# A change to a kernel

A Trainium2 kernel in raw Bass. Each change is traced through the code before it is run; then its result is given, and at the end why.

## The inputs

From the reference program:

~~~python
kernel_name = 'mk_conv_attn_hybrid_d2_conv_nhwc256_r4_64897f'
~~~

The reference program's inputs, by name, type and shape:

~~~text
x: float32 [8, 16, 16, 64]
L0_conv_dw_w: float32 [3, 3, 1, 64]
L0_conv_dw_b: float32 [64]
L0_conv_om_w: float32 [64, 216]
L0_conv_om_b: float32 [216]
L0_conv_vp_w: float32 [64, 64]
L0_conv_vp_b: float32 [64]
L0_conv_op_w: float32 [64, 64]
L1_attn_Wq: float32 [64, 64]
L1_attn_bq: float32 [64]
L1_attn_Wk: float32 [64, 64]
L1_attn_bk: float32 [64]
L1_attn_Wv: float32 [64, 64]
L1_attn_bv: float32 [64]
L1_ffn_gate_w: float32 [64, 16]
L1_ffn_gate_b: float32 [16]
L1_ffn_w1: float32 [16, 64, 128]
L1_ffn_w2: float32 [16, 64, 128]
L1_ffn_w3: float32 [16, 128, 64]
~~~

## The kernel

This version passes the check below. Parts that the changes do not touch are left out, as marked.

~~~python
from contextlib import ExitStack
import concourse.bass as bass
from concourse import mybir
F32 = mybir.dt.float32
F32R = mybir.dt.float32r
BF16 = mybir.dt.bfloat16
I32 = mybir.dt.int32
U32 = mybir.dt.uint32
ALU = mybir.AluOpType
ACT = mybir.ActivationFunctionType
AX_X = mybir.AxisListType.X
P = 128
IMAGES, H, W, C = 8, 16, 16, 64
PIX = H * W
TT = IMAGES * PIX // P
TPI = PIX // P
GROUPS = 8
GC = C // GROUPS
TAPS = 9
OFFSETS = 2 * TAPS
OMJ = 3 * TAPS
DUO = 2
DUOS = GROUPS // DUO
QUADS = 4
SLABS = IMAGES // 2
SELS = 9
ROWS = 120
BANK = 512
PAIRS = (TAPS + 1) // 2
BATCHES = TAPS
WPI = 2 * BATCHES
TRING, PROD, LAG = 3, 4, 1
EXPERTS, HIDDEN = 16, 128
SCALE = float(C) ** -0.5
GN_EPS, LN_EPS = 1e-5, 1e-5
COUPLES = IMAGES // 2
CAP = IMAGES * PIX
DEAD = EXPERTS * CAP
ROW = C + 2
STEPS = (2 * CAP - EXPERTS) // P + EXPERTS
BLANK = 16 * ROW
BLANKS = 9
def positive(value):
    return not isinstance(value, int) or value > 0
def count(eng, value):
    return value if isinstance(value, int) else eng.snap(value)
def spread(ap, dim, n):
    ap = ap.unsqueeze(dim)
    return ap.broadcast_to([n if k == dim else size for k, size in enumerate(ap.shape)])
KEEP = {"pair": P, "fold": 2 * 32, "rows": DUO, "vp_w": 2 * C, "vp_bias": 2 * DUO * GC, "op_w": C, "dw": TAPS,
        "dw_bias": 1, "om_b": QUADS, "kernel_at": QUADS}
START = {"om_w": QUADS * P, "sel": SELS * P, "grid": QUADS * PIX}
KEEP_COLS, START_COLS = sum(KEEP.values()), sum(START.values())
def columns(pack):
    ends, end = [], 0
    for width in pack.values():
        ends.append(slice(end, end + width))
        end += width
    return ends
def conv_stage(nc, d, t_tok, pack, pack_in, slots, blank_in):
    with ExitStack() as ctx:
        def sb(name, shape, dt=F32, where=ctx):
            return where.enter_context(nc.sbuf_tensor(name, shape, dt))
        def sem(name):
            return ctx.enter_context(nc.semaphore(name))
# ... lines 66 to 110 left out
        ps_t = [ctx.enter_context(nc.psum_tensor(f"ps_t{i}", [P, 2, BANK], F32)) for i in range(TRING)]
        ps_d = ctx.enter_context(nc.psum_tensor("ps_d", [P, BANK], F32))
        ps_m = ctx.enter_context(nc.psum_tensor("ps_m", [P, BANK], F32))
# ... lines 114 to 152 left out
        Y, X, M = 0, 1, 2
        REPS = [(Y, 0), (M, 0), (Y, 1), (M, 1), (X, 0), (Y, 2), (M, 2), (Y, 3), (M, 3), (Y, 4), (M, 4),
                (X, 1), (X, 2), (X, 3)]
        JOBS = [("om", 0), ("om", 1), ("v", 0)] + [("rep", r) for r in range(len(REPS))]
        JOBS.insert(2 * LAG + 1, ("out", 0))
        RESIDUAL_AT = 2 * LAG + 1
        TAPS_AT = (4, 5, 7, 8, 10, 11, 13, 14, 16)
        XV_AT = 6
        FIRST = [(Y, 0), (M, 0), (X, 0), (Y, 1), (M, 1), (X, 1), (Y, 2),
                 (M, 2), (X, 2), (Y, 3), (M, 3), (X, 3), (M, 4), (Y, 4)]
        BY_ACT = [job for job in FIRST if job[0] == Y or job == (X, 3)]
        BY_DVE = [job for job in FIRST if job not in BY_ACT]
        TURNED = 2
        FIRST_B = PAIRS - TURNED
        def first_bank(r):
            return ps_m[:, :] if r % 7 == 6 else ps_t[r % 7 // 2][:, r % 7 % 2, :]
        def outs(n, r):
            return len(REPS) * n + r - len(BY_DVE)
        def pair_taps(k):
            return slice(2 * k, min(2 * k + 2, TAPS))
        def product(w, par):
            return prod[(WPI * par + w) % PROD]
        block = ctx.enter_context(nc.Block())
        @block.sync
        def _(sp):
            sp.dma_start(x_turned[:, :, :, :].rearrange("p s y x -> p (s y x)"), d["x_turned"]).then_inc(x_in, 16)
            sp.dma_start(keep[:, :], d["keep"]).then_inc(keep_in, 16)
            sp.dma_start(start[:, :], d["start"]).then_inc(start_in, 16)
            sp.dma_start(t_tok[:, :, :], xview).then_inc(tokens_in, 16)
            sp.dma_start(pack[:, :], d["attention"]).then_inc(pack_in, 16)
            def blank_slots(first, last):
                view = slots[0:DEAD, :].rearrange("(p r) c -> p (r c)", p=P).rearrange("p (j a b) -> p j a b", a=2, b=BLANK)
                for j in range(first, last):
                    sp.dma_start(view[:, j, :, :], spread(blank[:, :], 1, 2)).then_inc(blank_in, 16)
            def fill(n, par):
                used = count(sp, WPI * (n - 1))
                if positive(used):
                    sp.wait_ge(weighted, used)
                for k in range(PAIRS):
                    sp.wait_ge(a_done, PAIRS * n + k + 1)
                    for m in range(DUOS):
                        src = a[32 * m:32 * m + 32, pair_taps(k), :]
                        sp.dma_start(a_rep[par][:, m, pair_taps(k), :],
                                     src.unsqueeze(1).broadcast_to([32, 4, src.shape[1], PIX]))\
                          .then_inc(a_filled[k][m // 2], 16)
            sp.wait_ge(blanked, 1)
            blank_slots(0, 3)
            fill(0, 0)
            blank_slots(3, 5)
            fill(1, 1)
            blank_slots(5, 8)
            sp.dma_start(slots[DEAD:DEAD + P, :], blank[:, 0:ROW]).then_inc(blank_in, 16)
            with sp.Fori(1, IMAGES // 2) as it:
                for par in range(2):
                    fill(2 * it + par, par)
# ... lines 208 to 227 left out
            def values(n, slab):
                if positive(n):
                    pe.wait_ge(om_copied, 2 * n + 2)
                pe.wait_ge(xv_ready, slab + 1)
                for y in range(H):
                    for m in range(DUOS):
                        mm = pe.matmul(ps_m[32 * m:32 * m + 32, 32 * y:32 * y + 32],
                                       xv[:, y, :, :].rearrange("p r x -> p (r x)"),
                                       vp_w[:, :, 16 * m:16 * m + 16], start=True, stop=True)
                mm.then_inc(v_ps, 1)
            def output(i, free_sem, free):
                pe.wait_ge(d_copied, i + 1)
                pe.wait_ge(free_sem, free)
                for t in range(TPI):
                    for h in range(2):
                        mm = pe.matmul(ps_m[:, t * C:(t + 1) * C],
                                       d_sb[:, h * PIX + t * P:h * PIX + (t + 1) * P], op_w,
                                       start=h == 0, stop=h == 1)
                mm.then_inc(out_ps, 1)
            def spread_out(kind, k, bank):
                if k < PAIRS - 1:
                    parts = [(k, 2 * kind), (k, 2 * kind + 1)]
                else:
                    parts = [(0, 6), (1, 7)] if kind == Y else [(2, 8)]
                for s, (q, which) in enumerate(parts):
                    mm = pe.matmul(bank[:, s * PIX:(s + 1) * PIX], sel[:, which, :], om_r[:, q, :],
                                   start=True, stop=True)
                mm.then_inc(rep_ps, 1)
# ... lines 256 to 271 left out
            def replicate(r, n, free_sem, free):
                kind, k = REPS[r]
                pe.wait_ge(free_sem, free)
                if r in (0, 5):
                    pe.wait_ge(om_low, 2 * n + (1 if r == 0 else 2))
                spread_out(kind, k, ps_m[:, :])
            def emptied(t):
                for r in (7 + 2 * t, 8 + 2 * t):
                    if FIRST[r] in BY_ACT:
                        pe.wait_ge(rep_out, BY_ACT.index(FIRST[r]) + 1)
                    else:
                        pe.wait_ge(first_out, BY_DVE.index(FIRST[r]) + 1)
# ... lines 284 to 329 left out
            def freed(s, n):
                kind, r = JOBS[s]
                if kind == "om":
                    return om_copied, 2 * n + r + 1
                return rep_out, outs(n, r + 1)
            def ahead_of(s, n, slab, par, out):
                kind, r = JOBS[s - 1]
                if kind == "out":
                    return (t_done, n - 1) if out else ahead_of(s - 1, n, slab, par, out)
                if kind == "v":
                    return (v_done, slab + 1) if par else ahead_of(s - 1, n, slab, par, out)
                return freed(s - 1, n)
# ... lines 342 to 396 left out
            def values_in(s):
                act.wait_ge(xn_ready, s + 1)
                if positive(s):
                    act.wait_ge(v_ps, s)
                act.activation(xv[:, :, :, :], spread(inner(s), 2, DUO), ACT.Copy).then_inc(xv_ready, 1)
            def copy_offsets(half, n):
                act.wait_ge(om_ps, 2 * n + half + 1)
                if positive(2 * n + half - 1):
                    act.wait_ge(om_low, 2 * n + half - 1)
                bank = ps_m[:, :] if positive(n) else ps_t[0][:, half, :]
                for q in range(2):
                    op = act.activation(om_f[0:ROWS, 2 * half + q, :], bank[0:ROWS, q * PIX:(q + 1) * PIX],
                                        ACT.Identity, bias=om_bias[0:ROWS, 2 * half + q:2 * half + q + 1])
                op.then_inc(om_copied, 1)
            def high_offsets(half, n):
                act.wait_ge(om_copied, 2 * n + half + 1)
                if positive(len(REPS) * n):
                    act.wait_ge(rep_ps, len(REPS) * n)
                act.activation(om_r[0:ROWS, 2 * half:2 * half + 2, :], om_f[0:ROWS, 2 * half:2 * half + 2, :],
                               ACT.Copy).then_inc(om_high, 1)
# ... lines 417 to 438 left out
            def hat(r, n, par):
                kind, k = REPS[r]
                act.wait_ge(rep_out, outs(n, r + 1))
                for dst, done in ((a, a_hat), (b[par], b_done))[kind:(2 if k == PAIRS - 1 else kind + 1)]:
                    v = dst[:, pair_taps(k), :]
                    act.activation(v, v, ACT.Relu, bias=1.0, scale=-1.0).then_inc(done, 1)
            def copy_d(i):
                act.wait_ge(reduced, BATCHES * (i + 1))
                if positive(i):
                    act.wait_ge(out_ps, i)
                act.activation(d_sb[:, :], ps_d[:, :], ACT.Copy).then_inc(d_copied, 1)
# ... lines 450 to 470 left out
            def reps(n, npar, slab):
                for r, (kind, k) in enumerate(REPS):
                    copy_rep(r, n, npar)
                    if r and REPS[r - 1][0] != M:
                        hat(r - 1, n, npar)
                    if r == XV_AT and slab is not None:
                        values_in(slab)
                hat(len(REPS) - 1, n, npar)
# ... lines 479 to 552 left out
            def v_out(slab):
                dve.wait_ge(v_ps, slab + 1)
                if positive(2 * slab):
                    dve.wait_ge(vt_ready, 2 * slab)
                dve.tensor_tensor(v_sb[:, :, :, :, :].rearrange("p y h j c -> p y (h j c)"),
                                  ps_m[:, :].rearrange("p (y c) -> p y c", y=H),
                                  spread(vp_bias, 1, H), ALU.add).then_inc(v_done, 1)
# ... lines 560 to 576 left out
            def residual(i):
                if isinstance(i, int) and i == 0:
                    dve.wait_ge(tokens_in, 16)
                dve.wait_ge(out_ps, i + 1)
                t = t_tok[:, bass.ds(TPI * i, TPI), :].rearrange("p t c -> p (t c)")
                dve.tensor_tensor(t, ps_m[:, 0:TPI * C], t, ALU.add).then_inc(t_done, 1)
            def image(i, par, slab, at_slab, made):
                for w in range(WPI):
                    weight(w, i, par)
                    if par and made and w == 2:
                        v_out(at_slab)
                    if w == RESIDUAL_AT and not (isinstance(i, int) and i == 0):
                        residual(i - 1)
                    if slab is not None and w in TAPS_AT:
                        tap_step(TAPS_AT.index(w), slab)
# ... lines 592 to 594 left out
            def first_out_mask(k):
                dve.wait_ge(rep_ps, FIRST.index((M, k)) + 1)
                if k > 1:
                    dve.wait_ge(a_done, k - 1)
                wide = 2 if k < PAIRS - 1 else 1
                sign = -1.0 if k < TURNED else 1.0
                dve.tensor_scalar(mask[k % 2][:, 0:wide, :].rearrange("p t x -> p (t x)"),
                                  first_bank(FIRST.index((M, k)))[:, 0:wide * PIX], sign, None, ALU.mult)\
                   .then_inc(first_out, 1)
            def first_abs(k):
                dve.wait_ge(rep_ps, FIRST.index((X, k)) + 1)
                dve.tensor_scalar(b[0][:, pair_taps(k), :].rearrange("p t x -> p (t x)").bitcast(I32),
                                  first_bank(FIRST.index((X, k))).bitcast(I32), 0x7FFFFFFF, None, ALU.bitwise_and)\
                   .then_inc(first_out, 1)
            def first_turn(k):
                dve.wait_ge(first_out, BY_DVE.index((X, k)) + 1)
                v = b[0][:, pair_taps(k), :]
                dve.tensor_scalar(v, v, 1.0, 1.0, ALU.min, ALU.subtract).then_inc(first_hat, 1)
            for k in range(PAIRS):
                first_out_mask(k)
                if (X, k) in BY_DVE:
                    first_abs(k)
                if k < TURNED:
                    first_turn(k)
            image(0, 0, 1, None, True)
            image(1, 1, None, 1, True)
            with dve.Fori(1, IMAGES // 2 - 1) as it:
                image(2 * it, 0, it + 1, None, True)
                image(2 * it + 1, 1, None, it + 1, True)
            image(IMAGES - 2, 0, None, None, True)
            image(IMAGES - 1, 1, None, None, False)
            residual(IMAGES - 1)
        @block.gpsimd
        def _(pool):
            pool.memset(minus_half[:, :], -0.5).then_inc(zeroed, 1)
            pool.memset(xpad[:, :, :, :], 0.0).then_inc(zeroed, 1)
            pool.memset(blank[:, :], 1.0).then_inc(blanked, 1)
            pool.wait_ge(zeroed, 2)
            pool.wait_ge(gn_steps, 5)
            pool.tensor_tensor(grstd[:, :], gvar_eps[:, :], minus_half[:, :], ALU.pow).then_inc(gn_pow, 1)
            def low_offsets(half, n):
                if half == 0 and positive(n):
                    pool.wait_ge(a_done, PAIRS * n)
                pool.wait_ge(om_high, 2 * n + half + 1)
                q = slice(2 * half, 2 * half + 2)
                pool.tensor_tensor(om_r[64:ROWS, q, :], om_f[64:ROWS, q, :], om_r[64:ROWS, q, :].bitcast(F32),
                                   ALU.subtract).then_inc(om_low, 1)
            def tables(n, par, slab):
                pool.wait_ge(keep_in, 16)
                pool.wait_ge(om_low, 2 * n + 2)
                pool.wait_ge(v_done, slab + 1)
                if positive(WPI * (n - 1)):
                    pool.wait_ge(sampled, WPI * (n - 1))
                for j in range(DUO):
                    op = pool.tensor_tensor(vt[par][:, :, j, :, :].rearrange("p h y c -> p y h c"),
                                            v_sb[:, :, par, j, :].rearrange("p y (h c) -> p y h c", h=2),
                                            spread(spread(spread(rows[:, j], 1, H), 2, 2), 3, 4), ALU.mult)
                op.then_inc(vt_ready, 1)
            def masked(k, n, par):
                pool.wait_ge(a_hat, PAIRS * n + k + 1)
                if isinstance(n, int) and n == 0:
                    pool.wait_ge(first_out, BY_DVE.index((M, k)) + 1)
                v = a[:, pair_taps(k), :]
                wide = 2 if k < PAIRS - 1 else 1
                pool.tensor_tensor(v, v, mask[(PAIRS * par + k) % 2][:, 0:wide, :], ALU.mult).then_inc(a_done, 1)
            def image(n, par, slab):
                low_offsets(0, n)
                low_offsets(1, n)
                tables(n, par, slab)
                for k in range(PAIRS):
                    masked(k, n, par)
            image(0, 0, 0)
            image(1, 1, 0)
            image(2, 0, 1)
            with pool.Fori(1, IMAGES // 2 - 1) as it:
                image(2 * it + 1, 1, it)
                image(2 * it + 2, 0, it + 1)
            image(IMAGES - 1, 1, SLABS - 1)
ATTENTION = {"q_w": P, "k_w": P, "v_w": P, "v_bias": P, "gate_w": 2 * EXPERTS, "gate_bias": EXPERTS, "ident": P,
             "ones": P, "before": P, "q_bias": 1, "k_bias": 1, "expert_row": EXPERTS, "expert_at": EXPERTS,
             "step_at": 1, "step_row": 1}
ATTENTION_COLS = sum(ATTENTION.values())
def token_stage(nc, d, out, t_tok, pack, pack_in, rows, parts, blank_in):
    K = 2 * TPI
    RING, WRING = 12, 6
    LOADS = 4
    CHUNKS = 2 * COUPLES
    HALF = K // 2
    LN_STEPS = 2 * K + 1
    GATE_STEPS = 2 * K + 3
    with ExitStack() as ctx:
        def sb(name, shape, dt=F32):
            return ctx.enter_context(nc.sbuf_tensor(name, shape, dt))
        def ps(name):
            return ctx.enter_context(nc.psum_tensor(name, [P, 2, BANK], F32))
        def sem(name):
            return ctx.enter_context(nc.semaphore(name))
        two = range(2)
        at = {n: pack[:, cols] for n, cols in zip(ATTENTION, columns(ATTENTION))}
        ident, ones, q_bias, k_bias = at["ident"], at["ones"], at["q_bias"], at["k_bias"]
        minus_half = sb("minus_half2", [P, K])
        stats = [sb(f"ln_stats{s}", [P, K, 6]) for s in two]
        moments = [sb(f"ln_moments{s}", [P, COUPLES, K, 2]) for s in two]
        var_eps = [sb(f"ln_var{s}", [P, COUPLES, K]) for s in two]
        rstd = [sb(f"ln_rstd{s}", [P, COUPLES, K]) for s in two]
        normed = [sb(f"ln_out{s}", [P, TPI, 2, C]) for s in two]
        xt = [sb(f"xt{s}", [P, TPI * P]) for s in two]
        q_s = sb("q_s", [P, PIX])
        k_s = sb("k_s", [P, PIX])
        v_sb = [sb(f"v_tok{b}", [P, TPI, 2, C + 1]) for b in two]
        top = sb("score_max", [P, K])
        ntop = sb("score_nmax", [P, K])
        prob = sb("prob", [P, 2, TPI, PIX])
        prob_t = sb("prob_t", [P, 2, TPI, PIX])
        rsum = sb("prob_rsum", [P, K])
        logit = sb("logit", [P, K, EXPERTS])
        top8 = sb("top8", [P, K, 8])
        idx8 = sb("idx8", [P, K, 8], U32)
        gap = sb("gap", [P, K])
        gap_exp = sb("gap_exp", [P, K])
        gap_sum = sb("gap_sum", [P, K])
        chosen = sb("chosen", [P, K, 2])
        hot = sb("hot", [P, K, 2, EXPERTS])
        hots = sb("hots", [P, K, EXPERTS])
        tally = sb("tally", [P, COUPLES, EXPERTS])
        pick = sb("pick", [P, K, 2, EXPERTS])
        slot_f = sb("slot_f", [P, K, 2])
        slot_at = sb("slot_at", [P, TT, 2], I32)
        stage = sb("stage", [P, TT, 2, ROW])
        full = sb("full", [P, EXPERTS], I32)
        tiles = sb("tiles", [P, EXPERTS], I32)
        flat = sb("flat", [P, EXPERTS])
        ends = sb("ends", [P, EXPERTS])
        skip = sb("skip", [P, EXPERTS])
        past = sb("past", [P, EXPERTS])
        skipped = sb("skipped", [P, EXPERTS])
        sums = sb("sums", [P, 2])
        cols = sb("cols", [P, 2])
        table = sb("table", [2, P], I32)
        x_in = [sb(f"x_in{b}", [P, C + ROW]) for b in range(RING)]
        w_in = [sb(f"w_in{b}", [P, HIDDEN + C]) for b in range(WRING)]
        xs = [sb(f"xs{b}", [P, P]) for b in two]
        gated = [sb(f"gated{b}", [P, P]) for b in two]
        hidden = [sb(f"hidden{b}", [P, P]) for b in two]
        y_sb = [sb(f"y_sb{b}", [P, C]) for b in range(RING)]
        both = [sb(f"both{b}", [P, HALF, 2, C]) for b in range(CHUNKS)]
        added = [sb(f"added{b}", [P, HALF, C]) for b in range(CHUNKS)]
        bank_xv, bank_s, bank_p, bank_go = ps("ps_xv"), ps("ps_s"), ps("ps_p"), ps("ps_go")
        ps_x = [bank_xv[:, 0, 0:PIX], bank_go[:, 0, 0:PIX]]
        ps_qk = bank_xv[:, 0, :].rearrange("p (w x) -> p w x", w=2)
        ps_v = bank_xv[:, 1, 0:2 * P]
        ps_c = bank_xv[:, 1, 0:EXPERTS]
        ps_tab = bank_xv[0:2, 1, P:2 * P]
        ps_s = bank_s[:, :, :].rearrange("p i (t x) -> p i t x", t=TPI)
        ps_p = bank_p[:, :, :].rearrange("p i (k x) -> p i k x", k=TPI)
        ps_g = bank_go[:, 0, 0:K * EXPERTS]
        ps_r = bank_go[:, 0, K * EXPERTS:2 * K * EXPERTS]
        ps_o = bank_go[:, 1, 0:K * (C + 1)].rearrange("p (k c) -> p k c", k=K)
        ps_xt = [bank_xv[:, b, 0:P] for b in two]
        ps_h1 = [bank_s[:, b, 0:P] for b in two]
        ps_h2 = [bank_p[:, b, 0:P] for b in two]
        ps_y = [bank_go[:, b, 0:C] for b in two]
        cleared = sem("cleared2")
        ln_stat = [sem(f"ln_stat{s}") for s in two]
        ln_pow = [sem(f"ln_pow{s}") for s in two]
        ln_done = [sem(f"ln_done{s}") for s in two]
        x_ps = [sem(f"x_ps{s}") for s in two]
        x_done = [sem(f"x_done{s}") for s in two]
        qk_ps = sem("qk_ps")
        v_ps = sem("v_ps2")
        q_done = sem("q_done")
        k_done = sem("k_done")
        v_done = sem("v_done2")
        s_ps = sem("s_ps")
        max_step = sem("max_step")
        exp_done = sem("exp_done")
        p_ps = sem("p_ps")
        p_done = sem("p_done")
        o_ps = sem("o_ps")
        rsum_done = sem("rsum_done")
        res_done = sem("res_done")
        g_ps = sem("g_ps")
        g_step = sem("g_step")
        gap_done = sem("gap_done")
        gap_expd = sem("gap_expd")
        hots_done = sem("hots_done")
        tallied = sem("tallied")
        r_ps = sem("r_ps")
        pick_step = sem("pick_step")
        slot_step = sem("slot_step")
        slot_done = sem("slot_done")
        share_step = sem("share_step")
        share_done = sem("share_done")
        staged = sem("staged")
        placed = sem("placed")
        c_ps = sem("c_ps")
        tab_step = sem("tab_step")
        cols_done = sem("cols_done")
        tab_ps = sem("tab_ps")
        tab_done = sem("tab_done")
        x_here = [sem(f"x_here{b}") for b in range(RING)]
        w_here = [sem(f"w_here{b}") for b in range(WRING)]
        sent = [sem(f"sent{b}") for b in range(RING)]
        xt_ps = sem("xt_ps")
        xs_done = sem("xs_done")
        h_ps = sem("h_ps")
        silu_done = sem("silu_done")
        hidden_done = sem("hidden_done")
        y_ps = sem("y_ps")
        y_done = sem("y_done")
        both_in = [sem(f"both_in{b}") for b in range(CHUNKS)]
        sum_done = sem("sum_done")
        finished = sem("finished")
        stored = sem("stored")
        out_view = out.rearrange("n h w c -> (n h w) c").rearrange("(t p) c -> p t c", p=P)
        parts_view = parts.rearrange("(t p w) c -> p t w c", p=P, w=2)
        w_rows = d["experts"]
        def table_values(eng, line, s, most):
            ahead = min(LOADS, STEPS - s)
            return nc.values_load_multi_w_load_instructions(
                table[line:line + 1, s:s + ahead], engines=(eng.engine,), min_val=0, max_val=most,
                skip_runtime_bounds_check_because="the table's entries are clamped where they are made")[1]
        def uses(s):
            return s // RING + 1
        block = ctx.enter_context(nc.Block())
        @block.sync
        def _(sp):
            sp.wait_ge(tab_done, 1)
            sp.wait_ge(placed, 16 * 2 * TT)
            for s in range(STEPS):
                b = s % RING
                if s % LOADS == 0:
                    at_rows = table_values(sp, 0, s, DEAD)
                row = at_rows[s % LOADS]
                if positive(s - RING + 1):
                    sp.wait_ge(sent[b], 16 * (uses(s) - 1))
                sp.dma_start(x_in[b][:, 0:C], rows[bass.ds(row, P), 0:C]).then_inc(x_here[b], 16)
                sp.dma_start(x_in[b][:, C:C + ROW], rows[bass.ds(row, P), :]).then_inc(x_here[b], 16)
            for b in range(RING):
                sp.wait_ge(sent[b], 16 * ((STEPS - 1 - b) // RING + 1))
            for c in range(0, CHUNKS, 2):
                sp.dma_start(both[c][:, :, :, :], parts_view[:, HALF * c:HALF * (c + 1), :, :]).then_inc(both_in[c], 16)
            for c in range(0, CHUNKS, 2):
                sp.wait_ge(finished, c + 1)
                sp.dma_start(out_view[:, HALF * c:HALF * (c + 1), :], t_tok[:, HALF * c:HALF * (c + 1), :])\
                  .then_inc(stored, 16)
            sp.wait_ge(stored, 16 * CHUNKS)
        @block.vector
        def _(dve):
            def ln_stats(s, q):
                if s:
                    dve.wait_ge(res_done, q + 1)
                for k in range(K):
                    dve.bn_stats(stats[s][:, k, :], t_tok[:, K * q + k, :]).then_inc(ln_stat[s], 1)
            def ln_moments(s, q):
                dve.wait_ge(ln_stat[s], LN_STEPS * q + K)
                for k in range(K):
                    dve.bn_aggr(moments[s][:, q, k, :], stats[s][:, k, :]).then_inc(ln_stat[s], 1)
            def ln_variance(s, q):
                dve.wait_ge(ln_stat[s], LN_STEPS * q + 2 * K)
                dve.tensor_scalar(var_eps[s][:, q, :], moments[s][:, q, :, 1], LN_EPS, None, ALU.add)\
                   .then_inc(ln_stat[s], 1)
            def ln_apply(s, q):
                dve.wait_ge(ln_pow[s], q + 1)
                if positive(q):
                    dve.wait_ge(x_ps[s], q)
                    if s:
                        dve.wait_ge(staged, 2 * q)
                for k in range(K):
                    i, t = divmod(k, TPI)
                    op = dve.tensor_scalar(normed[s][:, t, i, :], t_tok[:, K * q + k, :], moments[s][:, q, k, 0:1],
                                           rstd[s][:, q, k:k + 1], ALU.subtract, ALU.mult)
                op.then_inc(ln_done[s], 1)
            def score_max(q):
                dve.wait_ge(s_ps, q + 1)
                dve.tensor_reduce(top[:, :], bank_s[:, :, :].rearrange("p i (t x) -> p (i t) x", t=TPI), AX_X, ALU.max)\
                   .then_inc(max_step, 1)
            def score_negate(q):
                dve.wait_ge(max_step, 2 * q + 1)
                if positive(q):
                    dve.wait_ge(exp_done, K * q)
                dve.tensor_scalar(ntop[:, :], top[:, :], -SCALE, None, ALU.mult).then_inc(max_step, 1)
            def invert_sums(q):
                dve.wait_ge(o_ps, q + 1)
                dve.reciprocal(rsum[:, :], ps_o[:, :, C]).then_inc(rsum_done, 1)
            def add_values(q):
                dve.wait_ge(rsum_done, q + 1)
                for k in range(K):
                    tokens = t_tok[:, K * q + k, :]
                    op = dve.scalar_tensor_tensor(out=tokens, in0=ps_o[:, k, 0:C], scalar=rsum[:, k:k + 1], in1=tokens,
                                                  op0=ALU.mult, op1=ALU.add)
                op.then_inc(res_done, 1)
            def gate_logits(q):
                dve.wait_ge(g_ps, q + 1)
                dve.tensor_tensor(logit[:, :, :].rearrange("p (i t) e -> p i t e", i=2),
                                  ps_g.rearrange("p (t i e) -> p i t e", t=TPI, i=2),
                                  spread(spread(at["gate_bias"], 1, TPI), 1, 2), ALU.add).then_inc(g_step, 1)
            def top_largest(q):
                dve.wait_ge(g_step, GATE_STEPS * q + 1)
                for k in range(K):
                    dve.max(top8[:, k, :], logit[:, k, :]).then_inc(g_step, 1)
            def top_index(q):
                dve.wait_ge(g_step, GATE_STEPS * q + 1 + K)
                if positive(q):
                    dve.wait_ge(gap_expd, q)
                dve.tensor_tensor(gap[:, :], top8[:, :, 1], top8[:, :, 0], ALU.subtract).then_inc(gap_done, 1)
                for k in range(K):
                    dve.max_index(idx8[:, k, :], top8[:, k, :], logit[:, k, :]).then_inc(g_step, 1)
# ... lines 903 to 915 left out
            def top_slot(q):
                dve.wait_ge(r_ps, q + 1)
                dve.tensor_tensor(pick[:, :, :, :], hot[:, :, :, :],
                                  spread(ps_r.rearrange("p (k e) -> p k e", k=K), 2, 2), ALU.mult).then_inc(pick_step, 1)
                dve.wait_ge(pick_step, q + 1)
                dve.tensor_reduce(slot_f[:, :, :], pick[:, :, :, :], AX_X, ALU.add).then_inc(slot_step, 1)
                dve.wait_ge(slot_step, q + 1)
                dve.tensor_copy(slot_at[:, K * q:K * (q + 1), :], slot_f[:, :, :]).then_inc(slot_done, 1)
            def top_share(q):
                dve.wait_ge(gap_expd, q + 1)
                dve.tensor_scalar(gap_sum[:, :], gap_exp[:, :], 1.0, None, ALU.add).then_inc(share_step, 1)
                dve.wait_ge(share_step, 2 * q + 1)
                first = stage[:, K * q:K * (q + 1), 0, C]
                dve.reciprocal(first, gap_sum[:, :]).then_inc(share_step, 1)
                dve.wait_ge(share_step, 2 * q + 2)
                dve.tensor_tensor(stage[:, K * q:K * (q + 1), 1, C], gap_exp[:, :], first, ALU.mult)\
                   .then_inc(share_done, 1)
# ... lines 933 to 957 left out
            def keep_x(s):
                dve.wait_ge(xt_ps, s + 1)
                if positive(s - 1):
                    dve.wait_ge(h_ps, s - 1)
                dve.tensor_copy(xs[s % 2][:, :], ps_xt[s % 2]).then_inc(xs_done, 1)
            def hide(s):
                dve.wait_ge(silu_done, s + 1)
                if positive(s - 1):
                    dve.wait_ge(y_ps, s - 1)
                dve.tensor_tensor(hidden[s % 2][:, :], ps_h2[s % 2], gated[s % 2][:, :], ALU.mult).then_inc(hidden_done, 1)
            def finish(q):
                dve.wait_ge(both_in[q], 16)
                dve.tensor_tensor(added[q][:, :, :], both[q][:, :, 0, :], both[q][:, :, 1, :], ALU.add).then_inc(sum_done, 1)
                dve.wait_ge(sum_done, q + 1)
                tokens = t_tok[:, HALF * q:HALF * (q + 1), :]
                dve.tensor_tensor(tokens, added[q][:, :, :], tokens, ALU.add).then_inc(finished, 1)
            def ln(s, q):
                ln_stats(s, q)
                ln_moments(s, q)
                ln_variance(s, q)
            def largest(q):
                score_max(q)
                score_negate(q)
            def residual(q):
                invert_sums(q)
                add_values(q)
            def choose(q):
                gate_logits(q)
                top_largest(q)
                top_index(q)
                top_hot(q)
            def place(q):
                top_slot(q)
                top_share(q)
            dve.wait_ge(pack_in, 16)
            ln(0, 0)
            ln(0, 1)
            ln_apply(0, 0)
            ln(0, 2)
            ln_apply(0, 1)
            ln(0, 3)
            largest(0)
            ln_apply(0, 2)
            residual(0)
            ln(1, 0)
            largest(1)
            ln_apply(1, 0)
            ln_apply(0, 3)
            choose(0)
            residual(1)
            ln(1, 1)
            largest(2)
            ln_apply(1, 1)
            place(0)
            choose(1)
            residual(2)
            ln(1, 2)
            largest(3)
            ln_apply(1, 2)
            place(1)
            choose(2)
            residual(3)
            ln(1, 3)
            place(2)
            ln_apply(1, 3)
            choose(3)
            place(3)
            step_table()
            keep_x(0)
            keep_x(1)
            hide(0)
            for s in range(STEPS):
                if s + 2 < STEPS:
                    keep_x(s + 2)
                if s + 1 < STEPS:
                    hide(s + 1)
            for c in range(CHUNKS):
                finish(c)
        @block.gpsimd
        def _(pool):
            pool.memset(minus_half[:, :], -0.5).then_inc(cleared, 1)
            for b in two:
                pool.memset(v_sb[b][:, :, :, C:C + 1], 1.0).then_inc(cleared, 1)
            pool.iota(stage[:, :, :, C + 1:C + 2].bitcast(I32), [[2 * P, TT], [1, 2]], base=0, channel_multiplier=2)\
                .then_inc(cleared, 1)
            pool.wait_ge(cleared, 4)
            def power(s, q):
                pool.wait_ge(ln_stat[s], LN_STEPS * (q + 1))
                pool.tensor_tensor(rstd[s][:, q, :], var_eps[s][:, q, :], minus_half[:, :], ALU.pow)\
                    .then_inc(ln_pow[s], 1)
            def place(q, half):
                pool.wait_ge(staged, 2 * (q + 1))
                pool.wait_ge(blank_in, 16 * BLANKS)
                pool.wait_ge(slot_done, q + 1)
                pool.wait_ge(share_done, q + 1)
                for k in range(K * q + HALF * half, K * q + HALF * (half + 1)):
                    for w in two:
                        pool.indirect_dma_start(
                            out=rows[:, :], out_offset=bass.IndirectOffsetOnAxis(ap=slot_at[:, k, w:w + 1], axis=0),
                            in_=stage[:, k, w, :], in_offset=None)\
                            .then_inc(placed, 16)
            def send(s):
                b = s % RING
                pool.wait_ge(y_done, s + 1)
                pool.indirect_dma_start(
                    out=parts[:, :],
                    out_offset=bass.IndirectOffsetOnAxis(ap=x_in[b][:, C + ROW - 1:C + ROW].bitcast(I32), axis=0),
                    in_=y_sb[b][:, :], in_offset=None, bounds_check=last_part, oob_is_err=False)\
                    .then_inc(sent[b], 16)
            for q in range(COUPLES):
                power(0, q)
            power(1, 0)
            power(1, 1)
            place(0, 0)
            power(1, 2)
            place(0, 1)
            place(1, 0)
            power(1, 3)
            place(1, 1)
            for q in (2, 3):
                for half in two:
                    place(q, half)
            last_part = pool.snap(2 * TT * P - 1)
            for s in range(STEPS):
                send(s)
        @block.scalar
        def _(act):
            act.wait_ge(pack_in, 16)
            def turned(s, q):
                act.wait_ge(x_ps[s], q + 1)
                if positive(q):
                    act.wait_ge(g_ps if s else v_ps, q)
                act.activation(xt[s][:, :], ps_x[s], ACT.Copy).then_inc(x_done[s], 1)
            def copy_qk(q):
                act.wait_ge(qk_ps, q + 1)
                if positive(q):
                    act.wait_ge(s_ps, q)
                act.activation(q_s[:, :], ps_qk[:, 0, :], ACT.Identity, bias=q_bias).then_inc(q_done, 1)
                act.activation(k_s[:, :], ps_qk[:, 1, :], ACT.Identity, bias=k_bias).then_inc(k_done, 1)
            def copy_v(q):
                act.wait_ge(v_ps, q + 1)
                act.wait_ge(cleared, 4)
                if positive(q - 1):
                    act.wait_ge(o_ps, q - 1)
                act.activation(v_sb[q % 2][:, :, :, 0:C], ps_v.rearrange("p (t i c) -> p t i c", t=TPI, i=2), ACT.Copy)\
                   .then_inc(v_done, 1)
            def exps(q, i):
                act.wait_ge(max_step, 2 * q + 2)
                if positive(q):
                    act.wait_ge(p_ps, 2 * q)
                for t in range(TPI):
                    k = TPI * i + t
                    act.activation(prob[:, i, t, :], ps_s[:, i, t, :], ACT.Exp, bias=ntop[:, k:k + 1], scale=SCALE)\
                       .then_inc(exp_done, 1)
            def copy_p(q, i):
                act.wait_ge(p_ps, 2 * q + i + 1)
                if positive(q):
                    act.wait_ge(o_ps, q)
                act.activation(prob_t[:, i, :, :], ps_p[:, i, :, :], ACT.Copy).then_inc(p_done, 1)
            def keep(q):
                act.wait_ge(ln_done[1], q + 1)
                for i in two:
                    k = K * q + TPI * i
                    act.activation(stage[:, k:k + TPI, :, 0:C], spread(normed[1][:, :, i, :], 2, 2), ACT.Copy)\
                       .then_inc(staged, 1)
            def gap_exps(q):
                act.wait_ge(gap_done, q + 1)
                if positive(q):
                    act.wait_ge(share_done, q)
                act.activation(gap_exp[:, :], gap[:, :], ACT.Exp).then_inc(gap_expd, 1)
            expert_rows = []
            def weights_in(s):
                b = s % WRING
                if s == 0:
                    act.wait_ge(tab_done, 1)
                if s % LOADS == 0:
                    expert_rows.extend(table_values(act, 1, s, (EXPERTS - 1) * P))
                if positive(s - WRING + 1):
                    act.wait_ge(y_ps, s - WRING + 1)
                act.dma_start(w_in[b][:, :], w_rows[bass.ds(expert_rows[s], P), :]).then_inc(w_here[b], 16)
            def silu(s):
                act.wait_ge(h_ps, s + 1)
                if positive(s - 1):
                    act.wait_ge(hidden_done, s - 1)
                act.activation(gated[s % 2][:, :], ps_h1[s % 2], ACT.Silu).then_inc(silu_done, 1)
            def shared(s):
                b = s % RING
                act.wait_ge(y_ps, s + 1)
                if positive(s - RING + 1):
                    act.wait_ge(sent[b], 16 * (uses(s) - 1))
                act.activation(y_sb[b][:, :], ps_y[s % 2], ACT.Copy, scale=x_in[b][:, C + ROW - 2:C + ROW - 1])\
                   .then_inc(y_done, 1)
            def weights(q):
                exps(q, 0)
                exps(q, 1)
            def turned_weights(q):
                copy_p(q, 0)
                copy_p(q, 1)
# ... lines 1156 to 1205 left out
        def _(pe):
            pe.wait_ge(pack_in, 16)
            def turn(s, q):
                pe.wait_ge(ln_done[s], q + 1)
                if positive(q):
                    pe.wait_ge(pick_step if s else k_done, q)
                for t in range(TPI):
                    mm = pe.transpose(ps_x[s][:, t * P:(t + 1) * P],
                                      normed[s][:, t, :, :].rearrange("p i c -> p (i c)"), ident)
                mm.then_inc(x_ps[s], 1)
            def project_qk(q):
                pe.wait_ge(x_done[0], q + 1)
                for c, n in enumerate(("q_w", "k_w")):
                    mm = pe.matmul(ps_qk[:, c, :], at[n], xt[0][:, :], start=True, stop=True)
                mm.then_inc(qk_ps, 1)
            def project_v(q):
                if positive(q):
                    pe.wait_ge(v_done, q)
                for t in range(TPI):
                    pe.matmul(ps_v[:, t * P:(t + 1) * P], xt[0][:, t * P:(t + 1) * P], at["v_w"], start=True, stop=False)
                    mm = pe.matmul(ps_v[:, t * P:(t + 1) * P], ones, at["v_bias"], start=False, stop=True)
                mm.then_inc(v_ps, 1)
            def scores(q):
                pe.wait_ge(q_done, q + 1)
                pe.wait_ge(k_done, q + 1)
                if positive(q):
                    pe.wait_ge(exp_done, K * q)
                for t in range(TPI):
                    for i in two:
                        h = slice(64 * i, 64 * i + 64)
                        mm = pe.matmul(ps_s[:, i, t, :], q_s[h, t * P:(t + 1) * P], k_s[h, :], start=True, stop=True)
                mm.then_inc(s_ps, 1)
            def turn_p(q):
                for i in two:
                    pe.wait_ge(exp_done, K * q + TPI * (i + 1))
                    if positive(2 * (q - 1) + i + 1):
                        pe.wait_ge(p_done, 2 * (q - 1) + i + 1)
                    for t in range(TPI):
                        for k in range(TPI):
                            mm = pe.transpose(ps_p[:, i, k, t * P:(t + 1) * P], prob[:, i, t, k * P:(k + 1) * P], ident)
                    mm.then_inc(p_ps, 1)
            def values(q):
                pe.wait_ge(v_done, q + 1)
                if positive(q):
                    pe.wait_ge(res_done, q)
                for i in two:
                    pe.wait_ge(p_done, 2 * q + i + 1)
                    for t in range(TPI):
                        for k in range(TPI):
                            mm = pe.matmul(ps_o[:, TPI * i + t, :], prob_t[:, i, k, t * P:(t + 1) * P],
                                           v_sb[q % 2][:, k, i, :], start=k == 0, stop=k == TPI - 1)
                mm.then_inc(o_ps, 1)
            def gate_product(q):
                pe.wait_ge(x_done[1], q + 1)
                for t in range(TPI):
                    mm = pe.matmul(ps_g[:, 2 * EXPERTS * t:2 * EXPERTS * (t + 1)], xt[1][:, t * P:(t + 1) * P],
                                   at["gate_w"], start=True, stop=True)
                mm.then_inc(g_ps, 1)
            def rank(q):
                pe.wait_ge(hots_done, q + 1)
                pe.matmul(ps_r, at["before"], hots[:, :, :].rearrange("p k e -> p (k e)"), start=True, stop=False)
                for k in range(K - 1):
                    pe.matmul(ps_r[:, EXPERTS * (k + 1):], ones, spread(hots[:, k, :], 1, K - 1 - k),
                              start=False, stop=False)
                if positive(q):
                    pe.wait_ge(tallied, q)
                for c in range(q):
                    pe.matmul(ps_r, ones, spread(tally[:, c, :], 1, K), start=False, stop=False)
                pe.matmul(ps_r, ones, spread(at["expert_row"], 1, K), start=False, stop=True).then_inc(r_ps, 1)
            def counts():
                pe.wait_ge(tallied, COUPLES)
                pe.wait_ge(v_done, COUPLES)
                for c in range(COUPLES):
                    mm = pe.matmul(ps_c, ones, tally[:, c, :], start=c == 0, stop=c == COUPLES - 1)
                mm.then_inc(c_ps, 1)
                pe.wait_ge(cols_done, 2)
                pe.matmul(ps_tab, cols[:, :], ident, start=True, stop=True).then_inc(tab_ps, 1)
            def turn_in(s):
                b = s % RING
                pe.wait_ge(x_here[b], 32 * uses(s))
                if positive(s - 1):
                    pe.wait_ge(xs_done, s - 1)
                pe.transpose(ps_xt[s % 2], x_in[b][:, 0:2 * C], ident).then_inc(xt_ps, 1)
            def products(s):
                b = s % WRING
                pe.wait_ge(xs_done, s + 1)
                pe.wait_ge(w_here[b], 16 * (s // WRING + 1))
                if positive(s - 1):
                    pe.wait_ge(hidden_done, s - 1)
                pe.matmul(ps_h1[s % 2], w_in[b][0:C, 0:HIDDEN], xs[s % 2][0:C, :], start=True, stop=True)
                pe.matmul(ps_h2[s % 2], w_in[b][C:P, 0:HIDDEN], xs[s % 2][C:P, :], start=True, stop=True)\
                  .then_inc(h_ps, 1)
            def output(s):
                b = s % WRING
                pe.wait_ge(hidden_done, s + 1)
                if positive(s - 1):
                    pe.wait_ge(y_done, s - 1)
                pe.matmul(ps_y[s % 2], hidden[s % 2][:, :], w_in[b][:, HIDDEN:HIDDEN + C], start=True, stop=True)\
                  .then_inc(y_ps, 1)
            turn(0, 0)
            project_qk(0)
            project_v(0)
            scores(0)
            turn(0, 1)
            project_qk(1)
            turn_p(0)
            values(0)
            scores(1)
            project_v(1)
            turn(0, 2)
            project_qk(2)
            turn(1, 0)
            project_v(2)
            turn_p(1)
            gate_product(0)
            values(1)
            scores(2)
            rank(0)
            turn(0, 3)
            project_qk(3)
            project_v(3)
            turn(1, 1)
            turn_p(2)
            gate_product(1)
            values(2)
            scores(3)
            rank(1)
            turn(1, 2)
            turn_p(3)
            gate_product(2)
            values(3)
            rank(2)
            turn(1, 3)
            gate_product(3)
            rank(3)
            counts()
            turn_in(0)
            turn_in(1)
            products(0)
            for s in range(STEPS):
                if s + 2 < STEPS:
                    turn_in(s + 2)
                if s + 1 < STEPS:
                    products(s + 1)
                output(s)
def shape_arrays(np):
    ident = np.eye(P, dtype=np.float32)
    pair = np.zeros((P, P), np.float32)
    for r in range(P):
        pair[r, r] = pair[r, r ^ 1] = 0.5
    fold = np.zeros((P, 2, 32), np.float32)
    for r in range(P):
        for h in range(2):
            fold[r, h, GC * h + 4 * (r // 64) + r % 4] = 1.0
    rows = (np.arange(P)[:, None] // 16 % DUO == np.arange(DUO)).astype(np.float32)
    sel = np.zeros((P, SELS, P), np.float32)
    at = np.arange(P)
    for which in range(SELS):
        for part in (0, 64):
            sel[part + 8 * min(which, 6) + at // 16, which, at] = 1.0
        if which in (0, 1, 6):
            sel[ROWS, which], sel[ROWS + 1, which] = -(at % 16), 1.0
        if which in (2, 3, 7):
            sel[ROWS, which], sel[ROWS + 2, which] = -(at % 16), 1.0
    grid = np.zeros((P, QUADS, H, W), np.float32)
    grid[ROWS] = 1.0
    grid[ROWS + 1] = np.arange(H)[:, None]
    grid[ROWS + 2] = np.arange(W)[None, :]
    kernel_at = np.zeros((P, QUADS), np.float32)
    for q in range(QUADS):
        for r, (tap, kind) in enumerate(places(q)):
            step = (tap % 3 - 1, tap // 3 - 1, 0)[kind]
            for part in (0, 64):
                kernel_at[part + 8 * r:part + 8 * r + 8, q] = step
    first = np.zeros((P, 1), np.float32)
    first[0] = 1.0
    expert_at = np.arange(EXPERTS, dtype=np.float32)[None, :]
    step_at = at.astype(np.float32).reshape(P, 1)
    return {"ident": ident, "pair": pair, "ones": np.ones((P, P), np.float32),
            "before": (at[:, None] < at[None, :]).astype(np.float32), "expert_row": first * expert_at * CAP,
            "expert_at": np.repeat(expert_at, P, 0), "step_at": step_at, "step_row": step_at * P,
            "fold": fold.reshape(P, -1), "rows": rows, "sel": sel.reshape(P, -1),
            "grid": grid.reshape(P, -1), "kernel_at": kernel_at}
def places(q):
    y, x, m = 1, 0, 2
    rows = [(2 * q, y), (2 * q + 1, y), (2 * q, x), (2 * q + 1, x), (2 * q, m), (2 * q + 1, m)]
    return rows + ([(TAPS - 1, (y, x, m)[q])] if q < 3 else [])
def laid_out(inputs, np):
    f = {k: np.asarray(v) for k, v in inputs.items()}
    rows = lambda v: np.ascontiguousarray(np.repeat(v.reshape(1, -1), P, 0))
    twice = lambda a: np.ascontiguousarray(np.concatenate([a, a], 0))
    om = f["L0_conv_om_w"].reshape(C, GROUPS, OMJ)
    bias = f["L0_conv_om_b"].reshape(GROUPS, OMJ)
    om_w = np.zeros((C, QUADS, P), om.dtype)
    om_b = np.zeros((P, QUADS), bias.dtype)
    for q in range(QUADS):
        for r, (tap, kind) in enumerate(places(q)):
            j = 2 * TAPS + tap if kind == 2 else 2 * tap + kind
            for part in (0, 64):
                om_w[:, q, part + 8 * r:part + 8 * r + 8] = om[:, :, j]
                om_b[part + 8 * r:part + 8 * r + 8, q] = bias[:, j]
    op = f["L0_conv_op_w"].reshape(DUOS, DUO, 2, 4, C).transpose(0, 2, 1, 3, 4)
    op_w = np.zeros((DUOS, 32, C), op.dtype)
    op_w[:, 0:16] = op.reshape(DUOS, 16, C)
    vp_bias = np.repeat(np.tile(f["L0_conv_vp_b"].reshape(DUOS, DUO * GC), (1, 2)), 32, 0)
    vp_w = np.zeros((2, C, 2, C), f["L0_conv_vp_w"].dtype)
    vp_w[0, :, 0] = vp_w[1, :, 1] = f["L0_conv_vp_w"]
    vp_w = vp_w.reshape(P, -1)
    x_turned = f["x"].reshape(SLABS, 2, PIX, C).transpose(1, 3, 0, 2).reshape(P, -1)
    def couple(m):
        both = np.zeros((2, C, 2, m.shape[1]), m.dtype)
        both[0, :, 0] = both[1, :, 1] = m
        return both.reshape(P, -1)
    v_bias = np.zeros((P, 2, C), f["L1_attn_bv"].dtype)
    v_bias[0] = f["L1_attn_bv"]
    experts = np.concatenate([np.concatenate([f["L1_ffn_w1"], f["L1_ffn_w2"]], 1), f["L1_ffn_w3"]], 2)
    return {
        "q_w": couple(f["L1_attn_Wq"].T), "k_w": couple(f["L1_attn_Wk"].T), "v_w": couple(f["L1_attn_Wv"].T),
        "q_bias": twice(f["L1_attn_bq"].reshape(C, 1)), "k_bias": twice(f["L1_attn_bk"].reshape(C, 1)),
        "v_bias": v_bias.reshape(P, -1), "gate_w": couple(f["L1_ffn_gate_w"]), "gate_bias": rows(f["L1_ffn_gate_b"]),
        "experts": np.ascontiguousarray(experts.reshape(EXPERTS * P, -1)),
# ... lines 1427 to 1431 left out
def packed(arrays, np):
    packs = {"keep": KEEP, "start": START, "attention": ATTENTION}
    members = {name for pack in packs.values() for name in pack}
    side = {p: np.ascontiguousarray(np.concatenate([arrays[n] for n in pack], 1)) for p, pack in packs.items()}
    return {**{n: a for n, a in arrays.items() if n not in members}, **side}
def program(nc, d, out):
    rows = nc.dram_tensor("rows", (DEAD + P, ROW), F32).ap()
    parts = nc.dram_tensor("parts", (2 * TT * P, C), F32).ap()
    with ExitStack() as ctx:
        t_tok = ctx.enter_context(nc.sbuf_tensor("t_tok", [P, TT, C], F32))
        pack = ctx.enter_context(nc.sbuf_tensor("attention_pack", [P, ATTENTION_COLS], F32))
        pack_in = ctx.enter_context(nc.semaphore("pack_in"))
        blank_in = ctx.enter_context(nc.semaphore("blank_in"))
        conv_stage(nc, d, t_tok, pack, pack_in, rows, blank_in)
        token_stage(nc, d, out, t_tok, pack, pack_in, rows, parts, blank_in)
def kernel(**inputs):
    import numpy as np
    import concourse.bacc as bacc
    from concourse.bass_utils import run_bass_kernel_spmd
    arrays = packed({**laid_out(inputs, np), **shape_arrays(np)}, np)
    nc = bacc.Bacc("TRN2", target_bir_lowering=False, num_devices=1)
    d = {name: nc.dram_tensor(f"in_{name}", a.shape, mybir.dt.from_np(a.dtype), kind="ExternalInput").ap()
         for name, a in arrays.items()}
    out = nc.dram_tensor("out", (IMAGES, H, W, C), F32, kind="ExternalOutput").ap()
    program(nc, d, out)
    result = run_bass_kernel_spmd(nc, [{f"in_{name}": a for name, a in arrays.items()}], core_ids=[0])
    return result.results[0]["out"]
~~~

## The check

Each version is built for the chip and then run in the instruction-level simulator with its race detector on. The run must end, and the outputs must be finite and agree with the reference within bounds. A version can fail by a data race, a semaphore race, a deadlock, NaN or inf, wrong values, a read of memory that it has not written, or a refusal by the build. The simulator fills memory that was never written with NaN and refuses most reads of bytes that still belong to an earlier tile.

## Change 1, to the kernel above

~~~diff
--- before.py
+++ after.py
@@ -678,6 +678,8 @@
     K = 2 * TPI
     RING, WRING = 12, 6
     LOADS = 4
+    STEP_BUSY = 128
+    BUSY, BUSY_FROM = 6, 26
     CHUNKS = 2 * COUPLES
     HALF = K // 2
     LN_STEPS = 2 * K + 1
@@ -1280,6 +1282,12 @@
                 mm.then_inc(c_ps, 1)
                 pe.wait_ge(cols_done, 2)
                 pe.matmul(ps_tab, cols[:, :], ident, start=True, stop=True).then_inc(tab_ps, 1)
+            def keep_busy():
+                pe.wait_ge(exp_done, K * COUPLES)
+                pe.wait_ge(placed, 16 * BUSY_FROM)
+                for _ in range(BUSY):
+                    pe.matmul(bank_s[:, 0, :], ident, prob[:, 0, :, :].rearrange("p t x -> p (t x)"),
+                              start=True, stop=True)
             def turn_in(s):
                 b = s % RING
                 pe.wait_ge(x_here[b], 32 * uses(s))
@@ -1339,6 +1347,7 @@
             gate_product(3)
             rank(3)
             counts()
+            keep_busy()
             turn_in(0)
             turn_in(1)
             products(0)
@@ -1347,6 +1356,7 @@
                     turn_in(s + 2)
                 if s + 1 < STEPS:
                     products(s + 1)
+                    pe.matmul(bank_xv[:, 0, P:P + STEP_BUSY], ident, prob[:, 0, 0, 0:STEP_BUSY], start=True, stop=True)
                 output(s)
 def shape_arrays(np):
     ident = np.eye(P, dtype=np.float32)
~~~

### Trace

1. The diff, hunk by hunk.
 - Constants: STEP_BUSY = 128, BUSY = 6, BUSY_FROM = 26.
 - New PE helper `keep_busy()`: waits `exp_done` and `placed`, then six matmuls of `ident` by `prob[:, 0]` into `bank_s[:, 0, :]`.
 - `keep_busy()` is called between `counts()` and `turn_in(0)`.
 - In the step loop, one matmul into `bank_xv[:, 0, P:P + STEP_BUSY]` follows `products(s + 1)` and precedes `output(s)`.

2. Operand legality. `prob[:, 0, :, :]` is F32 `[128, 2, 256]`, so 512 moving columns; 512 fp32 outputs are 2048 bytes, exactly one bank. The step matmul has 128 columns at 128..255 of a bank. `ident` is a 128 x 128 slice of the attention pack, covered by `pe.wait_ge(pack_in, 16)`. No SBUF or PSUM is added. Legal.

3. Is `prob` written before it is read? K = 4 and COUPLES = 4, so the wait is `exp_done >= 16`. `exps(q, i)` increments once per t: 4 per q, 16 in all, all by ACT in order. Every exp is therefore complete, and nothing printed writes `prob` afterwards. The step matmuls read the same finished bytes. Closed by `pe.wait_ge(exp_done, K * COUPLES)`.

4. Can the six matmuls overwrite live scores in `bank_s`? Readers are `score_max(3)` on DVE and `exps(3, ...)` on ACT. ACT waits `max_step >= 8`, which follows `score_max(3)`, so `exp_done = 16` covers both. The next writer is `products(0)`, on the same PE queue, with `start=True`; matmuls complete in program order. `silu(0)` reads only after `h_ps >= 1`. Closed.

5. What does `pe.wait_ge(placed, 16 * BUSY_FROM)` wait for? The value is 416. `placed` is raised by 16 per scatter in Pool's `place(q, half)`: K = 4, HALF = 2, two w per k, so 4 scatters a call, 8 per q, 32 in all, final value 512. The old wait, `sp.wait_ge(placed, 16 * 2 * TT)`, is for 512, the complete total, which only one set of increments can reach.
 Values after each q: 128, 256, 384, 512. The 26th scatter is the second of `place(3, 0)`, k = 12, w = 1. After it come scatters 27 and 28 in the same loop with no wait between, then 29 to 32, whose waits are already met.

6. Can other increments meet 416? Pool never waits on `placed`; its waits in `place` are `staged`, `blank_in`, `slot_done` and `share_done`, none of which follows completion of an earlier scatter. Scatters 25 to 32, and possibly earlier ones, may be in flight together. The Trainium skill's DMA page says a DMA's sixteen engine completions finish independently, that nothing orders DMAs across the engines, and that with two DMAs sharing one semaphore the later one's early increments can fill the earlier one's count. So 416 can be reached with parts of scatters 27 to 32 standing in for parts of 1 to 26. No data read depends on this wait, but the wait itself is ambiguous: different increments can meet it. Nothing printed closes this.

7. Deadlock? 416 is below 512, and the scatters need nothing from PE after `rank(3)`. `counts()` precedes `keep_busy()`. No cycle appears in the printed lines.

8. Does the step matmul collide in `bank_xv` bank 0? `ps_xt[0]` is `bank_xv[:, 0, 0:P]`: other columns, same bank, all quadrants.
 - s = 0: `turn_in(2)` writes `ps_xt[0]` and raises `xt_ps` to 3; `keep_x(2)` on DVE then reads that bank. `products(1)` waits `xs_done >= 2`, covering only `keep_x(0)` and `keep_x(1)`. The new matmul follows at once, unordered with `keep_x(2)`.
 - s = 1: `turn_in(3)` uses bank 1; `products(2)` waits `xs_done >= 3`, so `keep_x(2)` is finished. No clash.
 - Middle, s = 20: same as s = 0 with `keep_x(22)`.
 - Last trip that issues the matmul, s = STEPS - 2: no `turn_in` there; `products(s + 1)` waits for the last `keep_x`. Safe.
 The Trainium skill's PSUM page says a TensorE write and a VectorE read of one bank and quadrant collide even at disjoint columns. A second fault, then, on even steps.

9. Do values change? The new columns 128..255 are read by no step-loop instruction, and no accumulation group is open in that bank. Results stay finite and right absent collisions.

10. Weighing. The intermediate wait on `placed` comes first, in `keep_busy()` before the step loop, and its ambiguity exists on every schedule with concurrent scatters. The bank conflict in `bank_xv` comes later, from s = 0. The forecast is a semaphore race on `placed`, with the PSUM bank conflict the next most likely report.

Verdict before the run: it fails with a semaphore race (chance of passing: 17 in 100).

### Result

The version failed with a semaphore race.

~~~text
SemaphoreRace: PE (I-5633) waits for semaphore $185 placed >= 416, which can be met by Pool (I-4276) (incremented it to 16), Pool (I-4279) (incremented it to 32), Pool (I-4282) (incremented it to 48), Pool (I-4285) (incremented it to 64), Pool (I-4294) (incremented it to 80), Pool (I-4297) (incremented it to 96), Pool (I-4300) (incremented it to 112), Pool (I-4303) (incremented it to 128), Pool (I-4310) (incremented it to 144), Pool (I-4313) (incremented it to 160), Pool (I-4316) (incremented it to 176), Pool (I-4319) (incremented it to 192), Pool (I-4328) (incremented it to 208), Pool (I-4331) (incremented it to 224), Pool (I-4334) (incremented it to 240), Pool (I-4337) (incremented it to 256), Pool (I-4344) (incremented it to 272), Pool (I-4347) (incremented it to 288), Pool (I-4350) (incremented it to 304), Pool (I-4353) (incremented it to 320), Pool (I-4360) (incremented it to 336), 
~~~

## Trying a fix

Step 6 found it: I-5633 is the `placed >= 416` wait, which increments of unordered scatters 27 to 32 can also meet; the message's list is cut at 336. A repair needs the full 512. The bank conflict of step 8 is mended too, by using the idle bank.

~~~diff
--- before.py
+++ after.py
@@ -680,5 +680,5 @@
     LOADS = 4
     STEP_BUSY = 128
-    BUSY, BUSY_FROM = 6, 26
+    BUSY, BUSY_FROM = 6, 2 * TT
     CHUNKS = 2 * COUPLES
     HALF = K // 2
@@ -1357,5 +1357,6 @@
                 if s + 1 < STEPS:
                     products(s + 1)
-                    pe.matmul(bank_xv[:, 0, P:P + STEP_BUSY], ident, prob[:, 0, 0, 0:STEP_BUSY], start=True, stop=True)
+                    pe.matmul(bank_xv[:, (s + 1) % 2, P:P + STEP_BUSY], ident, prob[:, 0, 0, 0:STEP_BUSY],
+                              start=True, stop=True)
                 output(s)
 def shape_arrays(np):
~~~

`BUSY_FROM` becomes 32, so PE waits for 512, which needs every scatter. SP already waits for that total, and no scatter needs PE after `rank(3)`. Each step matmul uses the bank whose `keep_x(s + 1)` is finished by the wait `xs_done >= s + 2`. Bank 1 also held `ps_tab`; SP's `tab_done` wait before its loads likely orders its reader. The remaining risk is a left-out reader. A pass is expected. Chance of passing: 93 in 100.

The patched version passed the check.

The run confirms that a wait for the full 512 ends the race; the patched version was not run on a chip. It cures the fault with more order than needed: the six filler matmuls now start only after scatters 27 to 32 too, and that overlap is given up. The full 512 was not the only repair, as the try had it: a semaphore raised only by the first 26 scatters, waited for at its own total of 416, would keep the earlier start, if SP then waited for both semaphores' totals. The bank hunk was not tested alone, so it is not proven. The `ps_tab` reader's order was a guess at left-out lines.

## Why change 1 failed

A wait for a count is safe from an increment that it did not count when that increment is ordered after the wait, or after the increments that it counted. The Trainium skill's DMA page gives the ground: two DMAs in flight on one semaphore can fill each other's count. Scatters 27 to 32 are ordered after neither: Pool never waits for PE's new wait, nor for `placed` between scatters. Before the change, the only printed wait on `placed` was SP's for the complete total, which leaves no increment uncounted.

On a chip this wait passing early would harm no data: it only times filler matmuls. Their input is fixed by `exp_done`, and `products(0)` overwrites bank 0 of `bank_s` with `start=True` before `silu(0)` reads it. SP still waited for the complete total. To this wait only the checker objects; not run on a chip.

The trace in hindsight. Steps 5 and 6 decided it, and they hold: the 26th scatter is k = 12, w = 1, as stated.

The second fault, in step 8, is not shown by the message. The code supports it: `products(1)` needs only `xs_done >= 2`, so the added matmul is unordered with `keep_x(2)` reading `ps_xt[0]` in the same bank. By the rule that step 8 quotes, that is a collision even at disjoint columns, so it could harm a chip; it was not run alone. The patched version avoids it by `(s + 1) % 2`: the wait in `products(s + 1)` has already covered `keep_x(s + 1)`, the last printed reader of that bank.

To carry over. When a change adds a wait partway up a semaphore that several unordered DMAs raise, check that every increment the value leaves uncounted is ordered after the wait, or after the increments that it counts. That the value is the sum of exactly the DMAs meant, as 416 was, is not enough. Otherwise order those increments, wait for the full total, or give the DMAs meant a semaphore of their own.
